# A change to a kernel

A Trainium2 kernel in raw Bass. Each change is traced through the code before it is run; then its result is given, and at the end why.

## The inputs

From the reference program:

~~~python
kernel_name = 'mk_early_fusion_d1_tok_img1024_r4_497c3c'
~~~

The reference program's inputs, by name, type and shape:

~~~text
x: float32 [64, 3, 224, 224]
txt: float32 [64, 32, 256]
L0_tok_W1: float32 [768, 256]
L0_tok_b1: float32 [256]
L0_tok_W2: float32 [256, 256]
L0_tok_b2: float32 [256]
L0_attn_ln1_w: float32 [256]
L0_attn_Wq: float32 [256, 256]
L0_attn_Wk: float32 [256, 256]
L0_attn_Wv: float32 [256, 256]
L0_attn_rel_bias: float32 [32, 16]
L0_attn_scale: float32 [16]
L0_attn_Wo: float32 [256, 256]
L0_attn_ln2_w: float32 [256]
L0_attn_W1: float32 [256, 1024]
L0_attn_W2: float32 [1024, 256]
L0_ffn_Wr: float32 [256, 8]
L0_ffn_W1: float32 [8, 256, 1024]
L0_ffn_b1: float32 [8, 1024]
L0_ffn_W2: float32 [8, 1024, 256]
L0_ffn_b2: float32 [8, 256]
~~~

## The kernel

This version passes the check below. Parts that the changes do not touch are left out, as marked.

~~~python
import concourse.bass as bass
from concourse import mybir
from contextlib import ExitStack
import numpy as np
def relative_bucket_runs(distances, buckets, max_distance):
    exact = buckets // 2
    n = np.arange(1, distances, dtype=np.int32)
    large = exact + (np.log(n.astype(np.float32) / np.float32(exact))
                     / np.float32(np.log(max_distance / exact)) * np.float32(buckets - exact)).astype(np.int32)
    bucket = np.where(n < exact, n, np.minimum(large, buckets - 1))
    runs = []
    for d, k in zip(n.tolist(), bucket.tolist()):
# ... lines 13 to 17 left out
class Chain:
    def __init__(self, eng, sem, wait_apart):
        self.wait_apart = wait_apart
        self.eng, self.sem, self.base, self.n, self.loops = eng, sem, 0, 0, []
    def step(self, ins, apart=False):
        ins.then_inc(self.sem, 1)
        self.n += 1
        value = self.base + self.n
        if apart and not isinstance(value, int):
            value = self.eng.snap(self.eng.to_reg(value))
            self.wait_apart()
        self.eng.wait_ge(self.sem, value)
    def enter(self, trip, steps):
        self.loops.append((self.base, self.n, steps))
        self.base, self.n = trip * steps + (self.base + self.n), 0
# ... lines 33 to 36 left out
def early_fusion_kernel(nc, x, txt, tok_W1, tok_b1, tok_W2, tok_b2, ln1_w, Wq, Wk, Wv, rel_bias, scale, Wo,
# ... lines 38 to 40 left out
    B, C, IMG, _ = x.shape
    TXT, D = txt.shape[1], txt.shape[2]
    PS = 16
    GP = IMG // PS
    NP_ = GP * GP
    S = NP_ + TXT
    T = S // 2
    LASTP = NP_ - T
    N = B * S
    PAIRS = B // 2
    NT = 4
    W = NT * T
    NTILES = N // T
    H = scale.shape[0]
    HD = D // H
    HV = HD + 1
    HP = 64
    NBUCK = rel_bias.shape[0]
    KC = D // 128
    HID = W1.shape[1]
    MC = HID // 128
    NE = Wr.shape[1]
    CAP = max(4, -(-2 * N // NE))
    GROUPS = CAP // W
    SLOTC = CAP // T
    R = 128 // NE
    GT = NTILES // R
# ... lines 68 to 70 left out
    QW = S + T
# ... lines 72 to 76 left out
    xd = nc.dram_tensor("xn_rows", (N, XW), F32)
    zrow_d = nc.dram_tensor("bias_by_distance", (H, T, 2 * S - 1 + T), F32)
    mrow_d = nc.dram_tensor("bias_row_maximum", (H, S), F32)
    out_rows = out.rearrange("b s d -> (b s) d")
    ctx = ExitStack()
    with ctx:
        def sb(name, shape, dt=F32, stack=ctx):
            return stack.enter_context(nc.sbuf_tensor(name, shape, dt))
        def sem(name):
            return ctx.enter_context(nc.semaphore(name))
        logits = sb("logits", [T, NTILES, NE])
        ident = sb("ident", [128, 128])
        group_ones = sb("group_ones", [128, 128])
        earlier_ones = sb("earlier_ones", [128, 128])
        diff = sb("diff", [128, 128], I32)
        difff = sb("difff", [128, 128])
        neg_half = sb("neg_half", [T, 128])
        ln_eps = sb("ln_eps", [T, 128])
        rms_eps = sb("rms_eps", [T, 128])
        tok_p = sb("tok_p", [T, 1])
        tok_pi = sb("tok_pi", [T, 1], I32)
# ... lines 98 to 104 stand in the diff
        def s1(name, shape, dt=F32):
            return sb(name, shape, dt, p1)
        w1t = s1("w1t", [2 * KROW, HALF, D])
        w2t = s1("w2t", [128, KC, D])
# ... lines 109 to 111 left out
        wo = s1("wo", [128, KC, D])
        w1m = s1("w1m", [128, KC, HID])
        w2m = s1("w2m", [128, MC, D])
        wr = s1("wr", [128, KC, NE])
# ... lines 116 to 123 stand in the diff
        shift = s1("shift", [T, 2, H])
        img = [s1(f"img{b}", [2 * KROW, GP * IMG]) for b in range(2)]
        hid = s1("hid", [128, KC, 2 * NP_])
        h0 = s1("h0", [T, NT, D])
# ... lines 128 to 131 left out
        sqb = s1("sqb", [T, 2 * D])
        logitsT = sqb[0:NE, 0:W]
        ss = s1("ss", [T, NT, 2 * H])
        rn = s1("rn", [T, NT, 2 * H])
# ... lines 136 to 143 stand in the diff
        yn = s1("yn", [T, NT, D])
        yT = s1("yT", [128, KC, W])
        y2 = yn
        h0_copy = s1("h0_copy", [T, NT, D])
        hy = s1("hy", [T, NT, D])
        junk = s1("junk", [T, NT, D], BF16)
        hT = s1("hT", [128, MC, W])
# ... lines 151 to 205 left out
        def pb(name, shape):
            return ctx.enter_context(nc.psum_tensor(name, shape, F32))
        G = [pb(f"G{k}", [128, 512]) for k in range(2)]
        SC = [pb(f"SC{k}", [128, 2, 512]) for k in range(2)]
        Y = [pb(f"Y{k}", [128, 512]) for k in range(2)]
        tok_in, qkv_in, weights_in, consts_in = sem("tok_in"), sem("qkv_in"), sem("weights_in"), sem("consts_in")
        pool_consts = sem("pool_consts")
        zrow_ready, rows_out, toeplitz_in = sem("zrow_ready"), sem("rows_out"), sem("toeplitz_in")
        table_diff, table_exp, setup_done = sem("table_diff"), sem("table_exp"), sem("setup_done")
        img_in = [sem(f"img_in{b}") for b in range(2)]
        text_in = sem("text_in")
        filled = [sem(f"filled{k}") for k in range(2)]
        evacuated = [sem(f"evacuated{k}") for k in range(2)]
        ln1_stats, ln1_scales, xs_done = sem("ln1_stats"), sem("ln1_scales"), sem("xs_done")
# ... lines 220 to 225 stand in the diff
        h1_stored, xn2_stored = sem("h1_stored"), sem("xn2_stored")
        dve_step, pool_step = sem("dve_step"), sem("pool_step")
        exps_done, score_ready, score_stored = sem("exps_done"), sem("score_ready"), sem("score_stored")
        shifted = sem("shifted")
        scoreT_filled, counts_ready, counts_summed = sem("scoreT_filled"), sem("counts_ready"), sem("counts_summed")
        offs_ready, offs_summed, pos_ready, posT_filled, pos_copied = (
            sem("offs_ready"), sem("offs_summed"), sem("pos_ready"), sem("posT_filled"), sem("pos_copied"))
        phase2_init = sem("phase2_init")
        onehot_ready, onehot_used, list_filled, list_done = (
            sem("onehot_ready"), sem("onehot_used"), sem("list_filled"), sem("list_done"))
        idx_ready = sem("idx_ready")
        gathered = [sem(f"gathered{k}") for k in range(2)]
        scattered = [sem(f"scattered{k}") for k in range(2)]
        expert_in = [sem(f"expert_in{k}") for k in range(2)]
        fb2_in = sem("fb2_in")
        filled2 = [sem(f"filled2_{k}") for k in range(4)]
        evacuated2 = [sem(f"evacuated2_{k}") for k in range(4)]
        contrib_done = sem("contrib_done")
        squares_done, norms_summed, scales_ready = sem("squares_done"), sem("norms_summed"), sem("scales_ready")
        split_high, split_done = sem("split_high"), sem("split_done")
        h_high, h_split, x_high = sem("h_high"), sem("h_split"), sem("x_high")
        QKV = [("qk", 0), ("qk", 1), ("qk", 2), ("qk", 3), ("v", 0), ("v", 1)]
        BANKED = {
            "front": ([("xsT", 1)], [("xsT", 0)]),
# ... lines 250 to 267 stand in the diff
            "last": (BANKED["after"][0] + w1_blocks(0, 0, MC) + [("w2", 0), ("w2", 1)] + BANKED["router"],
                     BANKED["after"][1] + w1_blocks(1, 0, MC)),
        }
        class Part:
            def __init__(self, kind, i):
                self.kind, self.i, self.order = kind, i, ORDER[kind]
                count = lambda k: [len(blocks) for blocks in ORDER[k]]
                if kind == "first":
                    self.base = [0, 0]
                elif kind == "last":
# ... lines 278 to 280 left out
            def bank(self, *key):
                return 0 if key in self.order[0] else 1
# ... lines 283 to 285 left out
            def wait_filled(self, eng, *key):
                eng.wait_ge(filled[self.bank(*key)], self.count(*key))
            def wait_evacuated(self, eng, *key):
                eng.wait_ge(evacuated[self.bank(*key)], self.count(*key))
            def wait_free(self, eng, *key):
                k = self.bank(*key)
                n = self.order[k].index(key)
                if self.kind != "first" or n >= 1:
                    eng.wait_ge(evacuated[k], self.base[k] + n)
            def g(self, *key):
                return G[self.bank(*key)]
        pe = nc.tensor
        NG = H
        def pe_block(part, key, ins):
            ins.then_inc(filled[part.bank(*key)], 1)
# ... lines 301 to 318 left out
        def pe_tok2(part, j, b):
            if b == 0:
                if part.kind == "first":
                    for m in range(KC):
                        part.wait_evacuated(pe, "tok1", m)
                else:
                    for k in range(2):
                        pe.wait_ge(evacuated[k], part.base[k])
            part.wait_free(pe, "tok2", b)
            for half in range(2):
                n = T if half == 0 else LASTP
                at = b * NP_ + half * T
                for m in range(KC):
                    last = pe.matmul(part.g("tok2", b)[0:n, half * D:(half + 1) * D], hid[:, m, at:at + n],
                                     w2t[:, m, :], start=m == 0, stop=m == KC - 1)
            pe_block(part, ("tok2", b), last)
# ... lines 335 to 355 left out
        def pe_qkT(part, j, c):
# ... lines 357 to 361 left out
            dst = part.g(*key)[:, 0:W].bitcast(F16)
# ... lines 363 to 368 left out
        def pe_scores(part, j, g, first):
            b, pair = g // (H // 2), g % (H // 2)
            if b == 0:
                part.wait_evacuated(pe, "qkT", pair)
            if not (first and g < 2):
                pe.wait_ge(exp_done, NG * j + (g - 1))
            for hh in range(2):
                lo = HP * hh
                rows = slice(lo, lo + HP)
                o = b * S
                dst = SC[g % 2]
                pe.matmul(dst[0:T, hh, 0:S], qkT[rows, pair, 1, o:o + T], qkT[rows, pair, 0, o:o + S],
                          start=True, stop=True)
# ... lines 382 to 406 stand in the diff
                if m == 0:
                    part.wait_evacuated(pe, "y2T", c)
                last = pe.matmul(part.g("w1", m)[:, 0:W], w1m[:, c, m * 128:(m + 1) * 128], yT[:, c, :],
                                 start=c == 0, stop=c == KC - 1)
            pe_block(part, ("w1", m), last)
        def pe_w2(part, pieces):
            for n in pieces:
                b, t = n // 8, n // 4
                if n == 0:
                    for m in range(MC - 2, MC):
                        part.wait_evacuated(pe, "w1", m)
                if n % 8 == 0:
                    part.wait_free(pe, "w2", b)
                at = (t % 2) * D
                for m in range(2 * (n % 4), 2 * (n % 4) + 2):
                    last = pe.matmul(part.g("w2", b)[0:T, at:at + D], hT[:, m, t * T:(t + 1) * T], w2m[:, m, :],
                                     start=m == 0, stop=m == MC - 1)
                if n % 8 == 7:
                    pe_block(part, ("w2", b), last)
# ... lines 426 to 432 stand in the diff
            at = 0
            for slot, n in steps.items():
                SLOTS[slot].append(("next", m, range(at, at + n)))
                at += n
            assert at == 2 * HALF
        def pe_slot(part, j, slot):
# ... lines 439 to 444 stand in the diff
                    elif work[0] == "x2T":
                        pe_x2T(part, j - 1, work[1])
                    elif work[0] == "rtT":
                        pe_rtT(part, work[1])
                    elif work[0] == "rt":
                        pe_rt(part)
        def pe_attention(part, j):
            first = part.kind == "first"
            w2 = (lambda lo: None) if first else (lambda lo: pe_w2(part, range(lo, lo + 2)))
            w2(0)
            pe_qkT(part, j, 0)
            w2(2)
            pe_qkT(part, j, 1)
            pe_scores(part, j, 0, first)
            w2(4)
            pe_scores(part, j, 1, first)
            pe_qkT(part, j, 2)
            for g in range(NG):
                pe_slot(part, j, 2 * g)
                if g + 2 < NG:
# ... lines 465 to 473 stand in the diff
                pe_transposes(part, ("yT", c), lambda t: yn[:, t, c * 128:(c + 1) * 128])
        def pe_wo(part, j):
            for c in range(KC):
                part.wait_evacuated(pe, "yT", c)
            for b in range(2):
                part.wait_free(pe, "wo", b)
                for half in range(2):
                    t = 2 * b + half
                    for c in range(KC):
                        last = pe.matmul(part.g("wo", b)[0:T, half * D:(half + 1) * D], yT[:, c, t * T:(t + 1) * T],
# ... lines 484 to 494 left out
        def pe_rtT(part, c):
            part.wait_evacuated(pe, "x2T", c)
            if c == 0:
                part.wait_free(pe, "rtT", 0)
# ... lines 499 to 501 left out
        def pe_rt(part):
# ... lines 503 to 506 left out
            pe.wait_ge(evacuated[part.bank("rtT", 0)], copied)
# ... lines 508 to 525 left out
        def scale_at(tensor, kind, e, rows=128):
            flat = tensor[0:rows, :, :].rearrange("p k e -> p (k e)").bitcast(F32)
            at = e + kind * NE
            return flat[:, at:at + 1] if isinstance(at, int) else flat[:, bass.ds(at, 1)]
        def bank2(key):
            return (2 + BLK[key]) % 4
        def count2(n, key):
            return n * (NBLK // 4) + ((2 + BLK[key]) // 4 + 1)
        def wait_evacuated2(eng, n, key):
            eng.wait_ge(evacuated2[bank2(key)], count2(n, key) + 1)
# ... lines 536 to 542 stand in the diff
            for half in range(2):
                for c in range(C):
                    src = tok_W1[c * PS * PS:(c + 1) * PS * PS, :].rearrange("(y x) d -> y x d", x=PS)
                    lo = half * KROW + c * PS
                    sp.dma_start(w1t[lo:lo + PS, :, :], src[:, half * HALF:(half + 1) * HALF, :]).then_inc(tok_in, 16)
            def load_images(j):
                for b in range(2):
                    for half in range(2):
                        for c in range(C):
                            lo = half * KROW + c * PS
                            src = x[2 * j + b] if isinstance(j, int) else x[bass.ds(2 * j + b, 1)].rearrange("o c y x -> (o c) y x")
                            src = src[c].rearrange("(g r) x -> r g x", r=PS)
                            n = IMG - half * HALF
                            dst = img[b][lo:lo + PS, :].rearrange("p (g x) -> p g x", x=IMG)
                            sp.dma_start(dst[:, :, 0:n], src[:, :, half * HALF:]).then_inc(img_in[b], 16)
            def load_text(j):
                if not (isinstance(j, int) and j == 0):
                    sp.wait_ge(h0_kept, j)
                    sp.wait_ge(xa_done, j)
                src = txt[2 * j:2 * j + 2] if isinstance(j, int) else txt[bass.ds(2 * j, 2)]
                sp.dma_start(h0[LASTP:T, 1:NT:2, :], src.rearrange("b s d -> s b d")).then_inc(text_in, 16)
            def store_h1(part, j):
                part.wait_evacuated(sp, "w2", 1)
                dst = out_rows[bass.ds(j * W, W)] if not isinstance(j, int) else out_rows[j * W:(j + 1) * W]
                sp.dma_start(dst.rearrange("(t p) d -> p t d", p=T), hy[:, :, :]).then_inc(h1_stored, 16)
            def store_xn2(j):
                sp.wait_ge(xn2_done, j + 2)
                dst = xd[bass.ds(j * W, W), 0:D] if not isinstance(j, int) else xd[j * W:(j + 1) * W, 0:D]
                sp.dma_start(dst.rearrange("(t p) d -> p t d", p=T), xn2[:, :, :]).then_inc(xn2_stored, 16)
            load_images(0)
            sp.dma_start(w2t[:, :, :], tok_W2.rearrange("(c p) n -> p c n", p=128)).then_inc(tok_in, 16)
            sp.dma_start(b2t[:, :], tok_b2.partition_broadcast(T)).then_inc(tok_in, 16)
            load_text(0)
            for k, src in enumerate((Wq, Wk, Wv)):
                sp.dma_start(wqkv[:, :, k * D:(k + 1) * D], src.rearrange("(c p) n -> p c n", p=128)).then_inc(qkv_in, 16)
# ... lines 578 to 585 stand in the diff
            for k in range(2):
                h = k * (H // 2)
                m = mtmp[k][:, 0:H // 2 * QW].rearrange("p (h q) -> p h q", q=QW)
                sp.dma_start(bias_t[:, h:h + H // 2, 0:S], toep(h, S)).then_inc(toeplitz_in, 16)
                sp.dma_start(bias_t[:, h:h + H // 2, S:QW], toep(h, T)).then_inc(toeplitz_in, 16)
                sp.dma_start(m[:, :, 0:S], mx(h, 0, S)).then_inc(toeplitz_in, 16)
                sp.dma_start(m[:, :, S:QW], mx(h, T, T)).then_inc(toeplitz_in, 16)
            for dst, src in ((wo, Wo), (w1m, W1), (w2m, W2), (wr, Wr)):
                sp.dma_start(dst[:, :, :], src.rearrange("(c p) n -> p c n", p=128)).then_inc(weights_in, 16)
            first = Part("first", 0)
            first.wait_filled(sp, "tok1", 1)
            load_images(1)
            load_text(1)
            first.wait_filled(sp, "next", 1)
            load_images(2)
            with sp.Fori(1, PAIRS - 2) as i:
# ... lines 602 to 605 left out
                part.wait_filled(sp, "next", 1)
# ... lines 607 to 611 left out
            sp.wait_ge(phase2_init, 1)
            def load_expert(e):
                src = min(e, NE - 1)
                sp.dma_start(we1[e % 2][:, :, :], fW1[src].rearrange("(c p) n -> p c n", p=128)).then_inc(expert_in[e % 2], 16)
                sp.dma_start(we2[e % 2][:, :, :], fW2[src].rearrange("(c p) n -> p c n", p=128)).then_inc(expert_in[e % 2], 16)
            for e in range(2):
                load_expert(e)
            sp.dma_start(fb2b[:, :, :], fb2.partition_broadcast(T)).then_inc(fb2_in, 16)
            sp.wait_ge(score_ready, 1)
            sp.dma_start(xd[:, D:XW].rearrange("(t p) e -> p t e", p=T), score[:, :, :]).then_inc(score_stored, 16)
            for e in range(2, NE):
                sp.wait_ge(squares_done, 2 * (e - 1))
                load_expert(e)
            for e in range(2):
                sp.wait_ge(squares_done, 2 * (NE - 1 + e))
                load_expert(e)
            for e in range(2, NE + 1):
                sp.wait_ge(split_done, PIECES * (e - 1))
                load_expert(e)
            sp.wait_ge(h1_stored, 16 * (PAIRS + 1))
            sp.wait_ge(xn2_stored, 16 * (PAIRS + 1))
            sp.wait_ge(score_stored, 16)
# ... lines 634 to 640 stand in the diff
            for b in range(2):
                pe_tok2(part, 0, b)
            pe.wait_ge(setup_done, 1)
            pe_xsT(part, 0)
            pe_qkv(part, 0)
            pe_attention(part, 0)
            pe.wait_ge(weights_in, 16 * 4)
# ... lines 648 to 655 stand in the diff
                    pe_w1(part, m)
                pe_xsT(part, i)
                pe_w1(part, EARLY)
                pe_qkv(part, i)
                for m in range(EARLY + 1, MC):
                    pe_w1(part, m)
                pe_attention(part, i)
            with eng.Fori(1, PAIRS - 1) as i:
# ... lines 664 to 669 stand in the diff
            for m in range(MC):
                pe_w1(part, m)
            pe_w2(part, range(16))
            for c in range(KC):
                pe_x2T(part, PAIRS - 1, c)
# ... lines 675 to 682 left out
            with eng.Fori(0, 30) as k:
                pe.wait_ge(counts_ready, k + 1)
                pe.matmul(Y[1][:, 0:1], group_ones[:, :], cnt[:, 0:1], start=True, stop=True).then_inc(counts_summed, 1)
# ... lines 686 to 690 left out
            pe.matmul(Y[1][:, 2:3], earlier_ones[:, :], cnt[:, 2:3], start=True, stop=True).then_inc(offs_summed, 1)
            pe.wait_ge(offs_ready, 1)
            pe.matmul(Y[1][:, 3:4], earlier_ones[:, :], cnt[:, 3:4], start=True, stop=True).then_inc(offs_summed, 1)
# ... lines 694 to 722 left out
            def group(eb, half_n, k):
# ... lines 724 to 728 left out
                for b in range(2):
# ... lines 730 to 736 left out
                    for half in range(2):
                        t = 2 * b + half
                        for m in range(MC):
                            if t == 0:
                                pe.wait_ge(h_split, (n + 1) * MC + (m + 1))
# ... lines 742 to 766 left out
        def act_evacuate(part, key, dst, cols=W):
            part.wait_filled(act, *key)
            act.copy(dst, part.g(*key)[0:dst.shape[0], 0:cols]).then_inc(evacuated[part.bank(*key)], 1)
        @block.scalar
        def _(eng):
# ... lines 772 to 780 left out
            def qkT_evacuate(eng, part, c):
                part.wait_filled(eng, "qkT", c)
                eng.copy(qkT[:, c, :, :].rearrange("p s w -> p (s w)"),
                         part.g("qkT", c)[:, 0:W].bitcast(F16)).then_inc(evacuated[part.bank("qkT", c)], 1)
            def silu(part, key):
                part.wait_filled(act, *key)
                act.activation(hid[:, key[1], :], part.g(*key)[:, 0:2 * NP_], ACT.Silu,
                               bias=b1t[:, key[1]:key[1] + 1]).then_inc(evacuated[part.bank(*key)], 1)
# ... lines 789 to 791 left out
            def queries_keys(part, j):
# ... lines 793 to 796 left out
                for b in range(2):
                    part.wait_filled(act, "v", b)
                    src = part.g("v", b)[0:T, :].rearrange("p (t h d) -> p t h d", t=2, d=HD)
                    act.copy(v1[:, 2 * b:2 * b + 2, :, 0:HD], src).then_inc(evacuated[part.bank("v", b)], 1)
            def high_parts(j, tiles):
                for t in tiles:
                    act.wait_ge(qk_scaled, NT * j + (t + 1))
                    src = qkraw[:, t, :].rearrange("p (h d) -> p h d", d=HD)
                    act.copy(qkp[:, t, :, 0:HD], src).then_inc(qk_high, 1)
            def exps(part, j):
                first = part.kind == "first"
# ... lines 808 to 823 stand in the diff
                    for half in range(2):
                        t = 2 * b + half
                        last = act.activation(junk[:, t, :], y2[:, t, :], ACT.Square, scale=D ** -0.5,
                                              accum_out=ss2[:, t:t + 1])
                last.then_inc(y2_sums, 1)
            def y2_transposed(part):
                for c in range(KC):
                    act_evacuate(part, ("y2T", c), yT[:, c, :])
            def relu(part, ms):
                for m in ms:
                    part.wait_filled(act, "w1", m)
                    act.activation(hT[:, m, :], part.g("w1", m)[:, 0:W], ACT.Relu).then_inc(evacuated[part.bank("w1", m)], 1)
# ... lines 836 to 848 left out
            act.activation(bias_t[:, :, :], bias_t[:, :, :], ACT.Exp).then_inc(table_exp, 1)
# ... lines 850 to 875 left out
            act.activation(score[:, :, :], score[:, :, :], ACT.Exp).then_inc(exps_done, 1)
            for e in range(NE):
                act.wait_ge(expert_in[e % 2], 32 * (e // 2 + 1))
                for k, w in enumerate((we1, we2)):
                    if e or k:
                        act.wait_ge(squares_done, 2 * e + k)
                    src = w[e % 2][:, :, :].rearrange("p a b -> p (a b)")
# ... lines 883 to 891 left out
            for c in range(KC):
                act.wait_ge(filled2[c], 1)
                act.copy(xgT[:, 0, c, :], G2[c][:, 0:W]).then_inc(x_high, 1)
            def group(e, n, split):
# ... lines 896 to 902 left out
                act.wait_ge(h_split, (n + 1) * MC)
# ... lines 904 to 919 left out
            with eng.Fori(0, NE // 2) as E:
                for eb in range(2):
                    e = E * 2 + eb
                    with eng.Fori(0, GROUPS - 1) as g:
                        group(e, e * GROUPS + g, None)
                    act.wait_ge(expert_in[1 - eb], (E + (1 + eb)) * 32 + LOADS)
                    group(e, e * GROUPS + (GROUPS - 1), 1 - eb)
        dve = nc.vector
        @block.vector
# ... lines 929 to 941 stand in the diff
            step(dve.tensor_scalar(relb[:, :], relb[:, :], sc_col[:, 0:1], None, ALU.mult))
            for d, n, k in relative_bucket_runs(S, NBUCK, 128):
                last = dve.tensor_copy(zrow[:, S - 1 + d:S - 1 + d + n], relb[:, k:k + 1].to_broadcast([H, n]))
            step(last)
            dve.tensor_tensor_scan(mrow[:, 1:S], zrow[:, S:2 * S - 1], zrow[:, S:2 * S - 1], -3.0e38,
# ... lines 947 to 979 left out
            def evacuate(part, key, dst, cols=W):
                part.wait_filled(dve, *key)
                dve.tensor_copy(dst, part.g(*key)[0:dst.shape[0], 0:cols]).then_inc(evacuated[part.bank(*key)], 1)
            def stats(src, mv, done):
                for t in range(NT):
                    last = dve.bn_stats(st[:, t, :], src[:, t, :])
                step(last, apart=True)
                for t in range(NT):
                    last = dve.bn_aggr(mv[:, t, :], st[:, t, :])
                last.then_inc(done, 1)
            def front_a(part, j, first):
# ... lines 991 to 996 stand in the diff
                                      b2t[0:LASTP, :], ALU.add).then_inc(evacuated[part.bank("tok2", b)], 1)
                for b in range(2):
                    part.wait_evacuated(dve, "tok2", b)
# ... lines 1000 to 1014 left out
            def qk_norm(part, j):
# ... lines 1016 to 1035 left out
                for t in range(NT):
                    dve.wait_ge(qk_high, NT * j + (t + 1))
                    for s, at in ((0, HD), (H, 2 * HD)):
                        src = qkraw[:, t, s * HD:(s + H) * HD].rearrange("p (h d) -> p h d", d=HD)
                        dve.tensor_tensor(qkp[:, t, s:s + H, at:at + HD], src, qkp[:, t, s:s + H, 0:HD], ALU.subtract)
                    last = dve.tensor_copy(qkp[:, t, H:2 * H, HD:2 * HD], qkp[:, t, H:2 * H, 0:HD])
                last.then_inc(qk_normed, 1)
            def qkT_evacuate(part, c):
# ... lines 1044 to 1061 stand in the diff
                    dve.tensor_scalar(hT[:, m, :], part.g("w1", m)[:, 0:W], 0.0, None,
                                      ALU.max).then_inc(evacuated[part.bank("w1", m)], 1)
            def mlp_out(part, j, b):
                dve.wait_ge(r2_done, j + 1)
                dve.wait_ge(hy_done, 2 * (j + 1))
                part.wait_filled(dve, "w2", b)
                for half in range(2):
                    t = 2 * b + half
                    last = dve.scalar_tensor_tensor(hy[:, t, :], part.g("w2", b)[0:T, half * D:(half + 1) * D],
                                                    r2[:, t:t + 1], hy[:, t, :], ALU.mult, ALU.add)
                last.then_inc(evacuated[part.bank("w2", b)], 1)
                if b == 1:
                    part.wait_evacuated(dve, "w2", b)
# ... lines 1075 to 1084 left out
            def router_out(part, j):
                part.wait_filled(dve, "rt", 0)
                at = NT * j
                dst = logits[:, at:at + NT, :] if isinstance(j, int) else logits[:, bass.ds(at, NT), :]
                dve.tensor_copy(dst, part.g("rt", 0)[0:T, 0:NT * NE].rearrange(
                    "p (t e) -> p t e", e=NE)).then_inc(evacuated[part.bank("rt", 0)], 1)
            def tail(part, j):
                for b in range(2):
                    part.wait_filled(dve, "wo", b)
                    dve.tensor_tensor(y2[:, 2 * b:2 * b + 2, :], part.g("wo", b)[0:T, :].rearrange("p (t d) -> p t d", d=D),
                                      xa[:, 2 * b:2 * b + 2, :], ALU.add).then_inc(evacuated[part.bank("wo", b)], 1)
            def masked_probs(part, j):
                first = part.kind == "first"
                qkT_evacuate(part, 1)
# ... lines 1099 to 1112 stand in the diff
                        mlp_out(part, j - 1, 1)
                    if not first and g == 8:
                        second_norm(part, j - 1)
                    if not first and g == 12:
# ... lines 1117 to 1123 stand in the diff
            qk_norm(part, 0)
            bias_table()
            masked_probs(part, 0)
            def iteration(part, i):
                front_a(part, i, False)
                tail(part, i - 1)
                front_b(part, i)
# ... lines 1131 to 1142 stand in the diff
            mlp_out(part, j, 1)
            second_norm(part, j)
            router_transposed(part)
            router_out(part, j)
            part.wait_evacuated(dve, "rt", 0)
            dve.wait_ge(h1_stored, 16 * (PAIRS + 1))
            dve.wait_ge(xn2_stored, 16 * (PAIRS + 1))
# ... lines 1150 to 1203 left out
            for k in range(2):
                src = SC[1][0:T, k, :].rearrange("p (g r e) -> p g r e", g=GT // 2, e=NE)
                dst = posi[:, :, :].rearrange("p (r g) e -> p g r e", g=GT)[:, k * (GT // 2):(k + 1) * (GT // 2)]
# ... lines 1207 to 1225 left out
            def close_list(e):
                dve.wait_ge(onehot_used, (e + 1) * GROUPS)
                step(dve.tensor_scalar(idx_t[:, :], Y[0][0:T, SLOTC:2 * SLOTC], float(T), None, ALU.mult))
                dst = idx_all[:, bass.ds(e * SLOTC, SLOTC)]
                dve.tensor_tensor(dst, idx_t[:, :], Y[0][0:T, 0:SLOTC], ALU.add).then_inc(list_done, 1)
# ... lines 1231 to 1249 left out
            def x_low(c, bank, n):
                dve.wait_ge(x_high, n * KC + (c + 1))
                dve.tensor_tensor(xgT[:, 1, c, :], G2[bank][:, 0:W], xgT[:, 0, c, :],
                                  ALU.subtract).then_inc(evacuated2[bank], 1)
# ... lines 1254 to 1258 left out
            def group(e, eb, half_n, k, q, last_of_expert):
                n = half_n * 2 + k
                def h_low(m):
                    dve.wait_ge(h_high, n * MC + (m + 1))
# ... lines 1263 to 1305 left out
        def _(eng):
            chain = Chain(pool, pool_step, lambda: wait_apart(pool))
            step = chain.step
            for s in (xn2_stored, h1_stored):
                pool.sem_inc(s, 16)
            for s in (xn2_done, contrib_done, *evacuated2):
                pool.sem_inc(s, 1)
            pool.sem_inc(h_split, MC)
# ... lines 1314 to 1328 stand in the diff
                pool.wait_ge(ln1_stats, j + 1)
                step(pool.tensor_tensor(lt[:, 0, :], mv1[:, :, 1], ln_eps[:, 0:NT], ALU.add))
                step(rsqrt(lt[:, 1, :], lt[:, 0, :], NT))
# ... lines 1332 to 1353 left out
            def high_parts_again(j):
                for t in range(NT):
# ... lines 1356 to 1360 left out
                    src = qkraw[:, t, 0:D].rearrange("p (h d) -> p h d", d=HD)
# ... lines 1362 to 1426 left out
            pool.wait_ge(h1_stored, 16 * (PAIRS + 1))
            pool.wait_ge(xn2_stored, 16 * (PAIRS + 1))
# ... lines 1429 to 1459 left out
~~~

## The check

Each version is built for the chip and then run in the instruction-level simulator with its race detector on. The run must end, and the outputs must be finite and agree with the reference within bounds. A version can fail by a data race, a semaphore race, a deadlock, NaN or inf, wrong values, a read of memory that it has not written, or a refusal by the build. The simulator fills memory that was never written with NaN and refuses most reads of bytes that still belong to an earlier tile.

## Change 1, to the kernel above

~~~diff
--- before.py
+++ after.py
@@ -98,7 +98,6 @@
         diff_low = sb("diff_low", [128, 128], I32)
         iota_i = sb("iota_i", [T, 128], I32)
         iota_b = sb("iota_b", [T, 128], BF16)
-        first_col = sb("first_col", [T, T])
         all_ones = sb("all_ones", [128, 128])
         fb1c = sb("fb1c", [128, NE, MC])
         p1 = ExitStack()
@@ -116,8 +115,6 @@
         lnw = s1("lnw", [128, 2, KC])
         relb = s1("relb", [H, NBUCK])
         sc_col = s1("sc_col", [H, 1])
-        zrow = s1("zrow", [H, 2 * S - 1])
-        mrow = s1("mrow", [H, S])
         bias_t = s1("bias_t", [T, H, QW])
         sc_bc = s1("sc_bc", [T, H])
         sc_q = s1("sc_q", [T, NT, H])
@@ -136,8 +133,10 @@
         qkp = s1("qkp", [T, NT, 2 * H, HP], F16)
         qkT = s1("qkT", [128, H // 2, 2, W], F16)
         v1 = s1("v1", [T, NT, H, HV])
-        p0 = [s1(f"p0_{k}", [T, 2, QW]) for k in range(2)]
-        pm = [s1(f"pm_{k}", [T, 2, QW]) for k in range(2)]
+        pr = [s1(f"pr_{k}", [T, 2, QW]) for k in range(4)]
+        zrow = pr[0][0:H, :, :].rearrange("p h q -> p (h q)")[:, 0:2 * S - 1]
+        mrow = pr[1][0:H, :, :].rearrange("p h q -> p (h q)")[:, 0:S]
+        yU = s1("yU", [128, 4, S])
         nwt = s1("nwt", [T, NT * 2 * H])
         ident_h = s1("ident_h", [T, T], F16)
         yrec = s1("yrec", [T, 2, H])
@@ -220,6 +219,7 @@
         qk_scaled, qk_high, qk_copied, qk_normed = sem("qk_scaled"), sem("qk_high"), sem("qk_copied"), sem("qk_normed")
         scores_done, exp_done, probs_done, pv_done, y_normed = (
             sem("scores_done"), sem("exp_done"), sem("probs_done"), sem("pv_done"), sem("y_normed"))
+        y_zeroed, y_copied, y_turned = sem("y_zeroed"), sem("y_copied"), sem("y_turned")
         h0_kept, xa_done = sem("h0_kept"), sem("xa_done")
         hy_done, y2_sums, r2_done = sem("hy_done"), sem("y2_sums"), sem("r2_done")
         ln2_stats, ln2_scales, xn2_done = sem("ln2_stats"), sem("ln2_scales"), sem("xn2_done")
@@ -250,18 +250,19 @@
             "qkv": ([("qk", 0), ("qk", 2), ("v", 0)], [("qk", 1), ("qk", 3), ("v", 1)]),
             "qkT": [("qkT", c) for c in range(H // 2)],
             "after": ([("yT", 1), ("wo", 0), ("y2T", 0)], [("yT", 0), ("wo", 1), ("y2T", 1)]),
+            "turn": [("yq", 0), ("yq", 1)],
             "router": [("x2T", 0), ("x2T", 1), ("rtT", 0), ("rt", 0)],
         }
         EARLY = 3
         w1_blocks = lambda k, lo, hi: [("w1", m) for m in range(lo, hi) if m % 2 == k]
         body = (
             [("tok2", 0)] + BANKED["after"][0] + w1_blocks(0, 0, EARLY) + BANKED["front"][0] + BANKED["qkv"][0]
-            + w1_blocks(0, EARLY, MC) + [("w2", 0), ("w2", 1)] + BANKED["router"],
-            [("yT", 0), ("tok2", 1)] + BANKED["after"][1][1:] + w1_blocks(1, 0, EARLY) + BANKED["front"][1]
+            + w1_blocks(0, EARLY, MC) + [("w2", 0), ("w2", 1)] + BANKED["turn"] + BANKED["router"],
+            [("tok2", 1)] + BANKED["after"][1] + w1_blocks(1, 0, EARLY) + BANKED["front"][1]
             + w1_blocks(1, EARLY, EARLY + 1) + BANKED["qkv"][1] + w1_blocks(1, EARLY + 1, MC) + BANKED["qkT"],
         )
         ORDER = {
-            "first": ([("tok1", 0), ("tok2", 0)] + BANKED["front"][0] + BANKED["qkv"][0] + [("next", 1)],
+            "first": ([("tok1", 0), ("tok2", 0)] + BANKED["front"][0] + BANKED["qkv"][0] + BANKED["turn"] + [("next", 1)],
                       [("tok1", 1), ("tok2", 1)] + BANKED["front"][1] + BANKED["qkv"][1] + BANKED["qkT"] + [("next", 0)]),
             "body": (body[0] + [("next", 1)], body[1] + [("next", 0)]),
             "final": body,
@@ -382,25 +383,39 @@
                 last = pe.matmul(dst[0:T, hh, S:QW], qkT[rows, pair, 1, o + T:o + S], qkT[rows, pair, 0, o + T:o + S],
                                  start=True, stop=True)
             last.then_inc(scores_done, 1)
-        def pe_pv(part, j, g, hh, first):
-            b, pair = g // (H // 2), g % (H // 2)
-            h = 2 * pair + hh
-            if hh == 0:
-                pe.wait_ge(probs_done, NG * j + (g + 1))
-            if h == 0:
-                if not (first and b == 0):
-                    pe.wait_ge(y_normed, 2 * j + b)
-                pe.matmul(Y[0][0:T, 0:H * HV], first_col[:, :], v1[:, 2 * b + 1, :, :].rearrange("p h d -> p (h d)"),
-                          start=True, stop=False, skip_group_check=True)
-            cols = slice(h * HV, (h + 1) * HV)
-            pe.matmul(Y[1][0:T, cols], pm[g % 2][:, hh, T:S], v1[:, 2 * b, h, :],
-                      start=h == 0, stop=False, skip_group_check=True)
-            pe.matmul(Y[1][0:T, cols], pm[g % 2][:, hh, S:QW], v1[:, 2 * b + 1, h, :],
-                      start=False, stop=h == H - 1, skip_group_check=True)
-            last = pe.matmul(Y[0][0:T, cols], pm[g % 2][:, hh, 0:T], v1[:, 2 * b, h, :],
-                             start=False, stop=h == H - 1, skip_group_check=True)
-            if hh == 1:
-                last.then_inc(pv_done, 1)
+        QUADS = H // 4
+        def pe_pv(part, j, u, first):
+            b, quad = u // QUADS, u % QUADS
+            bank, at = quad // 2, quad % 2 * S
+            if quad % 2 == 0 and not (first and b == 0):
+                pe.wait_ge(y_copied, 4 * j + (2 * b + bank - 1))
+            pe.wait_ge(probs_done, NG * j + 2 * (u + 1))
+            heads = [(4 * quad + i, pr[(2 * u + i // 2) % 4][:, i % 2, :], Y[bank][32 * i:32 * i + HV, at:at + S])
+                     for i in range(4)]
+            for h, p, y in heads:
+                pe.matmul(y, v1[:, 2 * b, h, :], p[:, 0:S], start=True, stop=False, skip_group_check=True)
+            for h, p, y in heads:
+                pe.matmul(y[:, T:S], v1[:, 2 * b + 1, h, :], p[:, S:QW], start=False, stop=False, skip_group_check=True)
+            for h, p, y in heads:
+                last = pe.matmul(y[:, 0:1], v1[:, 2 * b + 1, h, :], v1[:, 2 * b + 1, h, HD:HV], start=False, stop=True,
+                                 skip_group_check=True)
+            last.then_inc(pv_done, 1)
+        def pe_turn(part, j, t):
+            b, half = t // 2, t % 2
+            if half == 0:
+                pe.wait_ge(y_copied, 4 * j + 2 * (b + 1))
+            if b == 0:
+                part.wait_free(pe, "yq", half)
+                dst = part.g("yq", half)
+            else:
+                dst = SC[0][:, half, :]
+            for quad in range(QUADS):
+                last = pe.transpose(dst[0:T, quad * 128:(quad + 1) * 128], yU[:, quad, half * T:(half + 1) * T],
+                                    ident[:, :])
+            if b == 0:
+                pe_block(part, ("yq", half), last)
+            else:
+                last.then_inc(y_turned, 1)
         def pe_w1(part, m):
             part.wait_free(pe, "w1", m)
             for c in range(KC):
@@ -426,7 +441,8 @@
         SLOTS = {n: [] for n in range(2 * NG)}
         for n, slot in enumerate((0, 1, 3, 4, 5, 6, 7, 8, 9, 10)):
             SLOTS[slot].append(("w2", range(6 + n, 7 + n)))
-        for slot, work in ((20, ("x2T", 0)), (21, ("x2T", 1)), (22, ("rtT", 0)), (23, ("rtT", 1)), (25, ("rt", 0))):
+        for slot, work in ((17, ("yq", 0)), (19, ("yq", 1)), (20, ("x2T", 0)), (21, ("x2T", 1)), (22, ("rtT", 0)),
+                           (23, ("rtT", 1)), (25, ("rt", 0))):
             SLOTS[slot].append(work)
         for m, steps in ((0, {11: 2, 12: 1, 13: 2, 14: 2, 15: 1, 16: 3, 17: 1, 18: 2, 19: 1, 24: 1}),
                          (1, {26: 3, 27: 3, 28: 3, 29: 3, 30: 2, 31: 2})):
@@ -439,6 +455,8 @@
             for work in SLOTS[slot]:
                 if work[0] == "next" and part.kind != "final":
                     pe_tok1(part, ("next", work[1]), work[2], j + 1)
+                elif work[0] == "yq":
+                    pe_turn(part, j, work[1])
                 elif part.kind != "first":
                     if work[0] == "w2":
                         pe_w2(part, work[1])
@@ -465,9 +483,9 @@
                     pe_scores(part, j, g + 2, first)
                 if g + 3 < H // 2:
                     pe_qkT(part, j, g + 3)
-                pe_pv(part, j, g, 0, first)
                 pe_slot(part, j, 2 * g + 1)
-                pe_pv(part, j, g, 1, first)
+                if g % 2 == 1:
+                    pe_pv(part, j, g // 2, first)
         def pe_yT(part, j):
             pe.wait_ge(y_normed, 2 * (j + 1))
             for c in range(KC):
@@ -536,7 +554,7 @@
         def wait_free2(eng, n, key):
             eng.wait_ge(evacuated2[bank2(key)], n * (NBLK // 4) + ((2 + BLK[key]) // 4 + 1))
         def wait_apart(eng):
-            eng.wait_ge(pool_consts, 6)
+            eng.wait_ge(pool_consts, 5)
         block = ctx.enter_context(nc.Block())
         @block.sync
         def _(sp):
@@ -578,8 +596,8 @@
             sp.wait_ge(zrow_ready, 1)
             pitch = 2 * S - 1 + T
             sp.dma_start(bass.AP(zrow_d, 0, [[T * pitch, H], [pitch + 1, T], [1, 2 * S - 1]]),
-                         zrow[:, :].unsqueeze(1).to_broadcast([H, T, 2 * S - 1])).then_inc(rows_out, 16)
-            sp.dma_start(mrow_d[:, :], mrow[:, :]).then_inc(rows_out, 16)
+                         zrow.unsqueeze(1).to_broadcast([H, T, 2 * S - 1])).then_inc(rows_out, 16)
+            sp.dma_start(mrow_d[:, :], mrow).then_inc(rows_out, 16)
             sp.wait_ge(rows_out, 32)
             toep = lambda h, n: bass.AP(zrow_d, h * T * pitch + S - 1, [[pitch, T], [T * pitch, H // 2], [1, n]])
             mx = lambda h, o, n: bass.AP(mrow_d, h * S + o, [[0, T], [S, H // 2], [1, n]])
@@ -634,7 +652,8 @@
         @block.tensor
         def _(eng):
             pe.wait_ge(tok_in, 16 * (2 * C + 2))
-            pe.wait_ge(pool_consts, 6)
+            pe.wait_ge(pool_consts, 5)
+            pe.wait_ge(y_zeroed, 1)
             part = Part("first", 0)
             for m in range(KC):
                 pe_tok1(part, ("tok1", m), range(2 * HALF), 0)
@@ -648,8 +667,10 @@
             pe.wait_ge(setup_done, 2)
             def iteration(part, i):
                 pe_tok2(part, i, 0)
+                for t in range(2, NT):
+                    pe_turn(part, i - 1, t)
+                pe_tok2(part, i, 1)
                 pe_yT(part, i - 1)
-                pe_tok2(part, i, 1)
                 pe_wo(part, i - 1)
                 pe_y2T(part, i - 1)
                 for m in range(EARLY):
@@ -664,6 +685,8 @@
                 iteration(Part("body", i), i)
             iteration(Part("final", PAIRS - 1), PAIRS - 1)
             part = Part("last", PAIRS)
+            for t in range(2, NT):
+                pe_turn(part, PAIRS - 1, t)
             pe_yT(part, PAIRS - 1)
             pe_wo(part, PAIRS - 1)
             pe_y2T(part, PAIRS - 1)
@@ -808,16 +831,28 @@
                 qkT_evacuate(act, part, 0)
                 for g in range(NG):
                     act.wait_ge(scores_done, NG * j + (g + 1))
-                    if not (first and g < 2):
-                        act.wait_ge(probs_done, NG * j + (g - 1))
-                    act.activation(p0[g % 2][:, :, :], SC[g % 2][0:T, :, 0:QW], ACT.Exp).then_inc(exp_done, 1)
+                    if not (first and g < 4):
+                        act.wait_ge(pv_done, NG // 2 * j + (g // 2 - 1))
+                    act.activation(pr[g % 4][:, :, :], SC[g % 2][0:T, :, 0:QW], ACT.Exp).then_inc(exp_done, 1)
                     if g % 2 == 0 and g + 2 < H // 2:
                         qkT_evacuate(act, part, g + 2)
+                    if g % 4 == 1 and g > 1:
+                        y_copy(part, j, g // 4 - 1)
                     if not first and 11 <= g < 11 + KC:
                         x2_transposed(part, g - 11)
+                y_copy(part, j, 3)
                 if part.kind != "final":
                     for m in range(KC):
                         silu(part, ("next", m))
+            def y_copy(part, j, n):
+                b, bank = n // 2, n % 2
+                act.wait_ge(pv_done, NG // 2 * j + 2 * (n + 1))
+                if b == 1:
+                    part.wait_filled(act, "yq", 1)
+                elif part.kind != "first":
+                    act.wait_ge(y_turned, 2 * j)
+                act.copy(yU[:, 2 * bank:2 * bank + 2, :].rearrange("p q s -> p (q s)"),
+                         Y[bank][:, 0:2 * S]).then_inc(y_copied, 1)
             def squares(part):
                 for b in range(2):
                     part.wait_evacuated(act, "wo", b)
@@ -929,13 +964,15 @@
         def _(eng):
             chain = Chain(dve, dve_step, lambda: wait_apart(dve))
             step = chain.step
-            dve.wait_ge(pool_consts, 6)
+            dve.wait_ge(pool_consts, 5)
             dve.tensor_scalar(diff_low[:, :], diff[:, :], NE - 1, None, ALU.bitwise_and)
             step(dve.tensor_scalar(difff[:, :], diff[:, :], 128.0, None, ALU.is_gt))
             step(dve.tensor_scalar(group_ones[:, :], diff_low[:, :], 0.0, None, ALU.is_equal))
             dve.tensor_tensor(earlier_ones[:, :], difff[:, :], group_ones[:, :], ALU.mult)
             dve.tensor_copy(iota_b[:, :], iota_i[:, :])
             dve.tensor_copy(tok_p[:, :], tok_pi[:, :])
+            dve.memset(Y[0][:, :], 0.0)
+            dve.memset(Y[1][:, :], 0.0).then_inc(y_zeroed, 1)
             dve.memset(zrow[:, 0:S], -3.0e38)
             dve.memset(mrow[:, 0:1], 0.0)
             dve.wait_ge(consts_in, 16 * (6 + NE))
@@ -991,6 +1028,9 @@
                 if not first:
                     dve.wait_ge(h0_kept, j)
                 for b in range(2):
+                    if b == 1 and not first:
+                        for half in range(2):
+                            normalise_turned(j - 1, half)
                     part.wait_filled(dve, "tok2", b)
                     dve.tensor_tensor(h0[:, 2 * b, :], part.g("tok2", b)[0:T, 0:D], b2t[:, :], ALU.add)
                     dve.tensor_tensor(h0[0:LASTP, 2 * b + 1, :], part.g("tok2", b)[0:LASTP, D:2 * D],
@@ -1044,18 +1084,17 @@
                 part.wait_filled(dve, "qkT", c)
                 dve.tensor_copy(qkT[:, c, :, :].rearrange("p s w -> p (s w)"),
                                 part.g("qkT", c)[:, 0:W].bitcast(F16)).then_inc(evacuated[part.bank("qkT", c)], 1)
-            def normalise_outputs(j, b):
-                dve.wait_ge(pv_done, NG * j + (NG // 2) * (b + 1))
-                for half in range(2):
-                    y = Y[half][0:T, 0:H * HV].rearrange("p (h d) -> p h d", d=HV)
-                    last = dve.reciprocal(yrec[:, half, :], y[:, :, HD])
-                step(last)
-                for half in range(2):
-                    y = Y[half][0:T, 0:H * HV].rearrange("p (h d) -> p h d", d=HV)
-                    dst = yn[:, 2 * b + half, :].rearrange("p (h d) -> p h d", d=HD)
-                    last = dve.tensor_tensor(dst, y[:, :, 0:HD],
-                                             yrec[:, half, :].unsqueeze(2).to_broadcast([T, H, HD]), ALU.mult)
-                last.then_inc(y_normed, 1)
+            def normalise(src, t):
+                y = src[0:T, 0:H * 32].rearrange("p (h d) -> p h d", d=32)
+                step(dve.reciprocal(yrec[:, t % 2, :], y[:, :, HD]))
+                return dve.tensor_tensor(yn[:, t, :].rearrange("p (h d) -> p h d", d=HD), y[:, :, 0:HD],
+                                         yrec[:, t % 2, :].unsqueeze(2).to_broadcast([T, H, HD]), ALU.mult)
+            def normalise_early(part, half):
+                part.wait_filled(dve, "yq", half)
+                normalise(part.g("yq", half), half).then_inc(evacuated[part.bank("yq", half)], 1)
+            def normalise_turned(j, half):
+                dve.wait_ge(y_turned, 2 * j + (half + 1))
+                normalise(SC[0][:, half, :], 2 + half).then_inc(y_normed, 1)
             def relu(part, ms):
                 for m in ms:
                     part.wait_filled(dve, "w1", m)
@@ -1099,14 +1138,12 @@
                 for g in range(NG):
                     pair = g % (H // 2)
                     dve.wait_ge(exp_done, NG * j + (g + 1))
-                    if not (first and g < 2):
-                        dve.wait_ge(pv_done, NG * j + (g - 1))
-                    dve.tensor_tensor(pm[g % 2][:, :, :], p0[g % 2][:, :, :], bias_t[:, 2 * pair:2 * pair + 2, :],
+                    dve.tensor_tensor(pr[g % 4][:, :, :], pr[g % 4][:, :, :], bias_t[:, 2 * pair:2 * pair + 2, :],
                                       ALU.mult).then_inc(probs_done, 1)
                     if g % 2 == 0 and g + 3 < H // 2:
                         qkT_evacuate(part, g + 3)
-                    if g == NG // 2:
-                        normalise_outputs(j, 0)
+                    if g in (9, 10):
+                        normalise_early(part, g - 9)
                     if not first and g == 1:
                         mlp_out(part, j - 1, 0)
                     if not first and g == 6:
@@ -1117,7 +1154,6 @@
                         router_transposed(part)
                     if not first and g == 13:
                         router_out(part, j - 1)
-                normalise_outputs(j, 1)
             part = Part("first", 0)
             front_a(part, 0, True)
             front_b(part, 0)
@@ -1131,12 +1167,14 @@
                 qk_norm(part, i)
                 masked_probs(part, i)
             with eng.Fori(1, PAIRS - 1) as i:
-                chain.enter(i - 1, 25)
+                chain.enter(i - 1, 27)
                 iteration(Part("body", i), i)
             chain.leave(PAIRS - 2)
             iteration(Part("final", PAIRS - 1), PAIRS - 1)
             j = PAIRS - 1
             part = Part("last", PAIRS)
+            for half in range(2):
+                normalise_turned(j, half)
             tail(part, j)
             relu(part, range(4, MC))
             mlp_out(part, j, 0)
@@ -1314,15 +1352,13 @@
             step(pool.memset(ident[:, :], 0.0))
             pool.affine_select(out=ident[:, :], in_=ident[:, :], compare_op=ALU.not_equal, fill=1.0, base=0,
                                pattern=[[-1, 128]], channel_multiplier=1).then_inc(pool_consts, 1)
-            step(pool.memset(first_col[:, :], 0.0))
-            pool.memset(first_col[:, 0:1], 1.0).then_inc(pool_consts, 1)
             pool.memset(ln_eps[:, :], LN_EPS)
             pool.memset(rms_eps[:, :], RMS_EPS)
             pool.memset(neg_half[:, :], -0.5).then_inc(pool_consts, 1)
             pool.iota(diff[:, :], [[1, 128]], base=128, channel_multiplier=-1).then_inc(pool_consts, 1)
             pool.iota(iota_i[:, :], [[1, 128]], base=0, channel_multiplier=0).then_inc(pool_consts, 1)
             pool.iota(tok_pi[:, :], [[1, 1]], base=0, channel_multiplier=1).then_inc(pool_consts, 1)
-            pool.wait_ge(pool_consts, 6)
+            pool.wait_ge(pool_consts, 5)
             def rsqrt(dst, src, n):
                 return pool.tensor_tensor(dst, src, neg_half[0:T, 0:n], ALU.pow)
             def first_norm(j):
~~~

### Trace

1. Hunks in order.
 - `first_col` goes; `zrow` and `mrow` become views of `pr[0]` and `pr[1]`; `p0`/`pm` become four `pr` tiles; `yU` is new.
 - Semaphores `y_zeroed`, `y_copied`, `y_turned` are new.
 - Bank orders gain `yq` 0 and 1 in bank 0; bank 1 puts `tok2 1` before `yT 0`.
 - `pe_pv` is transposed and works on four heads; `pe_turn` transposes back into G or `SC[0]`; slots 17 and 19 call it.
 - `pool_consts` goes from 6 to 5.
 - PE iteration order changes; ACT gains `y_copy`; DVE gains memsets of Y, an in-place multiply, `normalise_early` and `normalise_turned`; the chain stride goes from 25 to 27.

2. Sizes. Slots reach 31, so NG = H = 16. `x2T` 0 and 1 give KC = 2, so D = 256, HD = 16, HV = 17, QUADS = 4. S = 2T, QW = 3T. `zrow` needs 2S-1 columns of 2·QW = 3S: it fits, as does `mrow`. SBUF: T + 3S - 1 floats are removed and 4S added, about 2S bytes more. T ≤ 128 bounds this at about 512 bytes; the total cannot be formed from the printed lines.

3. Do the aliases collide with the first `Exp` into `pr[0]`? The DMAs read `zrow` and `mrow`; the SP runs `sp.wait_ge(rows_out, 32)` before the toeplitz loads. DVE calls `bias_table()` before `masked_probs(part, 0)`. ACT's table `Exp` is printed ahead of the elided main sequence, and the wait on the table difference is left out. The values require it to follow the toeplitz data. With that edge, the chain runs DMA, SP, toeplitz, DVE, ACT, then `exps`. Could `exps(first)` precede the table `Exp`? Earlier code's exp 2 waited on `probs_done`, which needs the finished table, so that order would have hung. The printed lines support the order.

4. Constants. Pool increments are now ident, neg_half, diff, iota_i, tok_pi: 5. All printed waits say 5. `y_zeroed` comes from DVE, which needs only `pool_consts`; no cycle. The second memset carries the increment; the DVE queue is strict FIFO, and PE waits before touching Y.

5. Is the new matmul right? Stationary `v1[:, 2b, h, :]` is [T,17], moving `p[:, 0:S]` is [T,S], output [17,S] at partition 32i: 0, 32, 64, 96. The Trainium skill's TensorE page allows those column tiles, and 2S ≤ 512 stays in one bank. The second matmul adds keys T..S to queries T..S, width T. The third adds the second half's column sums to query 0 through the ones column `v1[..., HD:HV]`, replacing `first_col`. That this column holds ones is needed by the older denominator read at `y[:, :, HD]`; its initialisation is left out.

6. Accumulation bits. The four heads of a quad lie in four quadrants, so one head's `start=True` does not clear another's bits. The next quad's start clears the same bank again, but the earlier quad has finished and, by the skill's PSUM page, only bits are cleared, not data. Rows 17..31 of every quadrant are untouched by matmuls; the memset of `Y` left zeros there, so the 128-row copy reads written data. This closes.

7. Pr ring. u = 0 uses pr 0,1; u = 1 uses 2,3; u = 2 uses 0,1. ACT g = 4 and 5 wait `pv_done` 8j+1 (u = 0); g = 6 waits 8j+2. At j ≥ 1, g = 0 waits 8j-1, which covers u = 6, the last user of pr 0,1; g = 2 waits 8j. DVE waits `exp_done`, multiplies in place, and PE waits `NG * j + 2 * (u + 1)`. Closed.

8. Y reuse. `y_copied` thresholds: u = 0 waits 4j-1 (copy n = 2 of j-1), u = 2 waits 4j, u = 4 waits 4j+1, u = 6 waits 4j+2. Each names the last copy of that same bank. Copy n waits `pv_done` 8j+2(n+1), i.e. u = 2n+1. While ACT reads one bank, PE fills the other. No bank conflict.

9. `yU` reuse. n = 2,3 wait for `yq 1` filled, so both b = 0 transposes have read. n = 0,1 at j ≥ 1 wait `y_turned` 2j, the total through j-1. Layout: a transpose puts head 4·quad+i at column 32(4·quad+i), matching `"p (h d) -> p h d", d=32`; 16·32 = 512.

10. Bank orders. Bank 0 fills: tok2 0, yT 1, wo 0, y2T 0, the w1 blocks, front, qkv, w2 by slot 10, yq at 17 and 19, x2T at 20 and 21, rtT at 22/23, rt at 25, next 1 from 26. This equals the list. Bank 1 now has tok2 1, then yT 0, matching the moved `pe_tok2(part, i, 1)`. In "first", yq 0 has index 6, after three qkv blocks. "last" needs no yq, since its turns write `SC[0]`.

11. Does slot 17 deadlock? It waits `y_copied` 4j+2, copied at ACT g = 9. By PE g = 8 before slot 17, scores 9 and 10 and u = 0..3 have been issued. ACT exp 9 needs `pv_done` 8j+3 and the copy 8j+4: available. Slot 19 needs yq 0 evacuated at DVE g = 9, which needs exp 9. Slot 20 needs yq 1 evacuated at g = 10; scores 10 are already out. Closed.

12. Later slots. Slot 21 needs ACT g = 11, whose scores 11 went out at PE g = 9. Slot 22 needs x2T 1 copied at ACT g = 12; scores 12 went out at g = 10 and `pv_done` 8j+5 is u = 4 at g = 9. Copy n = 2 at ACT g = 13 needs u = 5 at PE g = 11, behind slot 23, which needs only ACT g = 12. Final copy n = 3 needs u = 7 at g = 15; next 1 uses G, not that copy. No cycle.

13. Can `SC[0]` be overwritten? Turns 2,3 of i-1 wait `y_copied` 4i, issued after exp 14 read `SC[0]` on the in-order ACT queue. Scores 0 of i overwrite it only after `pe_yT` has waited `y_normed` 2i, which are the two `normalise_turned` increments. The two halves are separate banks, so DVE may read half 0 while PE writes half 1.

14. DVE order. `front_a` evacuates tok2 0, then waits for turns that PE issues right after tok2 0, then tok2 1. PE's turns depend on ACT only, so there is no cycle. `yn` rows 0,1 are overwritten at g = 9,10, after `mlp_out` waited `hy_done` and `r2_done`, and after y2T on PE.

15. Chain count. Two `normalise_outputs` steps are replaced by two early and two turned: 25 - 2 + 4 = 27. The reciprocal is separated from its reader by `step`. Each DVE operation has one PSUM tensor input, and outputs go to SBUF. The memset writes fp32 PSUM. Legal.

16. Forecast. No fault followed from the printed lines. The riskiest new access is the reuse of `SC[0]` for the second-half transposes, closed by `pe.wait_ge(y_normed, 2 * (j + 1))` in `pe_yT`. Residual risk lies in elided table waits, and in fp32 column tiles at partition 96, for which the Trainium skill does not give an fp32 case. The version is expected to pass.

Verdict before the run: it passes the check (chance of passing: 80 in 100).

### Result

The version passed the check. It also gave the right result on a Trainium2 chip.

## Why change 1 passed

A near version deadlocked:

~~~text
DeadlockException: Deadlock detected!
simulate(): machine quiescent with 18 timeline(s) still parked — deadlock:
  Core 0: PE waits for ACT, ACT waits for PE.
  The program has branches, so an instruction said to be still to come may never run.
  Core 0: PE is stuck at I-1252 (Matmult, kernel.py:316): evacuated0 (Sem116) is 28 and must be >= 29. ACT I-3179 (TensorCopy, kernel.py:792) adds 1 on each pass of its loop, and ACT is stuck in that loop at I-3398; 53 more instructions would add to it.
[cut]
~~~

From that version to this one:

~~~diff
--- before.py
+++ after.py
@@ -442,6 +442,6 @@
         for n, slot in enumerate((0, 1, 3, 4, 5, 6, 7, 8, 9, 10)):
             SLOTS[slot].append(("w2", range(6 + n, 7 + n)))
-        for slot, work in ((17, ("yq", 0)), (20, ("yq", 1)), (21, ("x2T", 0)), (22, ("x2T", 1)), (23, ("rtT", 0)),
-                           (24, ("rtT", 1)), (28, ("rt", 0))):
+        for slot, work in ((17, ("yq", 0)), (19, ("yq", 1)), (20, ("x2T", 0)), (21, ("x2T", 1)), (22, ("rtT", 0)),
+                           (23, ("rtT", 1)), (25, ("rt", 0))):
             SLOTS[slot].append(work)
         for m, steps in ((0, {11: 2, 12: 1, 13: 2, 14: 2, 15: 1, 16: 3, 17: 1, 18: 2, 19: 1, 24: 1}),
@@ -1143,6 +1143,6 @@
                     if g % 2 == 0 and g + 3 < H // 2:
                         qkT_evacuate(part, g + 3)
-                    if g in (9, 11):
-                        normalise_early(part, (g - 9) // 2)
+                    if g in (9, 10):
+                        normalise_early(part, g - 9)
                     if not first and g == 1:
                         mlp_out(part, j - 1, 0)
@@ -1153,5 +1153,5 @@
                     if not first and g == 12:
                         router_transposed(part)
-                    if not first and g == 14:
+                    if not first and g == 13:
                         router_out(part, j - 1)
             part = Part("first", 0)
~~~

Bank 0 of G is shared through one counter: `wait_free` for a block demands `self.base[k] + n`, where n is its place in ORDER. PE, running in program order, must therefore issue blocks in exactly that order. Adding `("yq", 0), ("yq", 1)` to bank 0 pushes the router blocks two places later in ORDER, and the near version broke there.

In the passing version `("rt", 0)` sits in slot 25 and `("next", 1)` starts in slot 26. ORDER likewise places rt just before next 1. Slot 26 needs `router_out` at DVE g = 13. That needs scores 13, issued at PE g = 11, and `pv_done` 8j+5, given at PE g = 9, both earlier.

The near version put rt in slot 28, after next 1 had begun in slot 26. The recount fits the message. "first" has 9 blocks in bank 0, and the body has 20 before next 1, so next 1 in iteration 1 needs 9 + 20 = 29. The counter stood at 28: rt was unissued, and its fill lay behind the blocked PE instruction. The message names ACT as the other party; the missing increment is likely `router_out`'s on DVE. The blocked line itself is left out, likely in `pe_tok1`. The rule comes from the code's `wait_free`, and the message confirms it. The DVE moves to g = 10 and 13 alone: not run.

The trace in hindsight. The forecast was right. Step 10 decided it: "rt at 25, next 1 from 26" against the list.

One false detail there: "the w1 blocks, front, qkv, w2". The code gives w1 0 and 2, front, qkv, w1 4 and 6, then w2. The finding stands.

Step 12 ends "No cycle" without tracing slot 25, or slot 26's wait on DVE g = 13; both close. Step 16 ranked `SC[0]` reuse first, while the near run broke at slot order.

Steps 3, 5, 12 and 14 lean partly on left-out lines: the table wait, the ones column, the rest of `pe_rtT`, and the producers of `hy_done` and `r2_done`. The passes settle those for this version; the chip run settles fp32 column tiles at partition 96 here.

To carry over. When blocks are added to a bank whose waits count evacuations by list position, compare the issuing slots with the list order, and check that each block's predecessor is issued and evacuated before its first piece.
